# Splitting each item of the running PSUM sum into a high pass and a delayed low pass, with the ring and edge-weight waits rewritten to match

A Trainium2 kernel in raw Bass, reviewed for correctness before it was run.

## The reference

~~~python
import numpy as np
import jax
import jax.numpy as jnp
def _softmax(x, axis=-1):
    return jax.nn.softmax(x, axis=axis)
def _gelu(x):
    return jax.nn.gelu(x, approximate=True)
def _silu(x):
    return jax.nn.silu(x)
def _sigmoid(x):
    return jax.nn.sigmoid(x)
def _layernorm(x, axis=-1, eps=1e-05):
    m = jnp.mean(x, axis=axis, keepdims=True)
    v = jnp.var(x, axis=axis, keepdims=True)
    return (x - m) / jnp.sqrt(v + eps)
def _scatter_add(tgt, idx, src, axis=0):
    return tgt.at[idx].add(src)
def _segment_sum(src, seg, n):
    return jax.ops.segment_sum(src, seg, n)
kernel_name = 'mk_adj_preln_d2_adj_r2_011882'
def setup_inputs(seed: int=0):
    np.random.seed(seed)
    _w = jnp.asarray
    def _rec_inputs():
        import jax
        import jax.numpy as jnp
        _gk = jax.random.key(seed)
        x = -0.0005207 + 1.001 * jax.random.normal(jax.random.fold_in(_gk, 1), (8, 1024, 128), jnp.float32)
        _a = jax.random.bernoulli(jax.random.fold_in(_gk, 2), 0.0078125, (8, 1024, 1024))
        _a = jnp.logical_or(_a, jnp.swapaxes(_a, -1, -2))
        _a = jnp.logical_or(_a, jnp.eye(1024, dtype=bool))
        _af = _a.astype(jnp.float32)
        _af = _af * jax.random.uniform(jax.random.fold_in(_gk, 3), (8, 1024, 1024), jnp.float32, 0.05, 1)
        adj = _af
        return (x, adj)
    x, adj = _rec_inputs()
    def _L0_gnn_setup():
        import jax, jax.numpy as jnp
        import numpy as np
        key = jax.random.key(seed)
        k1, k2, k3, k4 = jax.random.split(key, 4)
        B, N, D = (8, 1024, 128)
        embeddings = jax.random.normal(k1, (B, N, D), dtype=jnp.float32)
        adjacency_matrix = jax.random.uniform(k2, (B, N, N), dtype=jnp.float32)
        cost_matrix = jax.random.uniform(k3, (B, N, N), dtype=jnp.float32)
        W = jax.random.normal(k4, (D, 2 * D), dtype=jnp.float32) * (1.0 / np.sqrt(2 * D))
        b = jnp.zeros((D,), dtype=jnp.float32)
        return {'embeddings': embeddings, 'adjacency_matrix': adjacency_matrix, 'cost_matrix': cost_matrix, 'W': W, 'b': b}
    _L0_gnn_all = _L0_gnn_setup()
    _L0_gnn_in = {k: v for k, v in _L0_gnn_all.items() if k in ('W', 'b')}
    del _L0_gnn_all
    def _L1_gnn_setup():
        import jax, jax.numpy as jnp
        import numpy as np
        EPS = 1e-12
        def _adapt_conv(h, edge_weight, W, b, is_last):
            h = h @ W + b
            norm = jnp.linalg.norm(h, axis=-1, keepdims=True)
            nh = h / jnp.maximum(norm, EPS)
            cos = jnp.einsum('bij,bkj->bik', nh, nh)
            ew = edge_weight * cos
            h = jnp.einsum('bpq,bqc->bpc', ew, h)
            if not is_last:
                h = jax.nn.relu(h)
            return h
        key = jax.random.key(seed)
        ks = jax.random.split(key, 8)
        B, N, D, H = (8, 1024, 128, 128)
        s = 1.0 / np.sqrt(D)
        return {'x': jax.random.normal(ks[0], (B, N, D), dtype=jnp.float32), 'edge_weight': jax.random.uniform(ks[1], (B, N, N), dtype=jnp.float32), 'W0': jax.random.normal(ks[2], (D, H), dtype=jnp.float32) * s, 'b0': jnp.zeros((H,), dtype=jnp.float32), 'W1': jax.random.normal(ks[3], (H, H), dtype=jnp.float32) * s, 'b1': jnp.zeros((H,), dtype=jnp.float32), 'W2': jax.random.normal(ks[4], (H, H), dtype=jnp.float32) * s, 'b2': jnp.zeros((H,), dtype=jnp.float32)}
    _L1_gnn_all = _L1_gnn_setup()
    _L1_gnn_in = {k: v for k, v in _L1_gnn_all.items() if k in ('W0', 'b0', 'W1', 'b1', 'W2', 'b2')}
    del _L1_gnn_all
    return {'x': x, 'adj': adj, 'L0_gnn_W': _L0_gnn_in['W'], 'L0_gnn_b': _L0_gnn_in['b'], 'L1_gnn_W0': _L1_gnn_in['W0'], 'L1_gnn_b0': _L1_gnn_in['b0'], 'L1_gnn_W1': _L1_gnn_in['W1'], 'L1_gnn_b1': _L1_gnn_in['b1'], 'L1_gnn_W2': _L1_gnn_in['W2'], 'L1_gnn_b2': _L1_gnn_in['b2']}
def reference(x, adj, L0_gnn_W, L0_gnn_b, L1_gnn_W0, L1_gnn_b0, L1_gnn_W1, L1_gnn_b1, L1_gnn_W2, L1_gnn_b2):
    import jax
    import jax.numpy as jnp
    def _L0_gnn_ref(embeddings, adjacency_matrix, cost_matrix, W, b):
        import jax, jax.numpy as jnp
        import numpy as np
        degree = adjacency_matrix.sum(axis=-1)[:, :, None]
        sum_neighbors = jnp.einsum('bid,bij->bjd', embeddings, cost_matrix) / degree
        concatenated = jnp.concatenate([embeddings, sum_neighbors], axis=-1)
        out = jnp.einsum('bnk,dk->bnd', concatenated, W) + b
        return jax.nn.relu(out)
    def _L1_gnn_ref(x, edge_weight, W0, b0, W1, b1, W2, b2):
        import jax, jax.numpy as jnp
        import numpy as np
        EPS = 1e-12
        def _adapt_conv(h, edge_weight, W, b, is_last):
            h = h @ W + b
            norm = jnp.linalg.norm(h, axis=-1, keepdims=True)
            nh = h / jnp.maximum(norm, EPS)
            cos = jnp.einsum('bij,bkj->bik', nh, nh)
            ew = edge_weight * cos
            h = jnp.einsum('bpq,bqc->bpc', ew, h)
            if not is_last:
                h = jax.nn.relu(h)
            return h
        params = [(W0, b0), (W1, b1), (W2, b2)]
        h = x
        n_layers = len(params)
        for i, (W, b) in enumerate(params):
            h = _adapt_conv(h, edge_weight, W, b, is_last=i == n_layers - 1)
        return h
    h = jnp.maximum(_layernorm(x, axis=-1), 0.0)
    x = x + _L0_gnn_ref(h, adj, adj, L0_gnn_W, L0_gnn_b)
    h = jnp.maximum(_layernorm(x, axis=-1), 0.0)
    x = x + _L1_gnn_ref(h, adj, L1_gnn_W0, L1_gnn_b0, L1_gnn_W1, L1_gnn_b1, L1_gnn_W2, L1_gnn_b2)
    return x
_drawn_inputs = setup_inputs
def setup_inputs(seed=0):
    import zlib
    import numpy as np
    out = dict(_drawn_inputs(seed))
    spreads = {'L0_gnn_b': (0.0, 0.1),
     'L1_gnn_b0': (0.0, 0.1),
     'L1_gnn_b1': (0.0, 0.1),
     'L1_gnn_b2': (0.0, 0.322)}
    factors = {}
    for name, (base, spread) in spreads.items():
        noise = np.random.default_rng([zlib.crc32(name.encode()), seed]).standard_normal(out[name].shape)
        drawn = base * np.exp(spread * noise) if base else spread * noise
        out[name] = jnp.asarray(drawn.astype(out[name].dtype))
    for name, factor in factors.items():
        out[name] = (out[name] * factor).astype(out[name].dtype)
    return out
~~~

## The kernel before

This version passed the check below.

~~~python
from contextlib import ExitStack
import concourse.bass as bass
from concourse import mybir
ALU = mybir.AluOpType
ACT = mybir.ActivationFunctionType
F32 = mybir.dt.float32
F32R = mybir.dt.float32r
AX = mybir.AxisListType.X
P = 128
SLOTS = 32
HI_AHEAD, LO_AHEAD, COS_AHEAD = 2, 1, 3
RING = 4
PHASE_AT = {2: 0, 1: 8, 0: 16, 3: 24}
LAG = {2: 2, 1: 1, 0: 0, 3: 2}
LN_EPS = 1e-5
NORM_EPS = 1e-12
def build(nc, x, adj, adj_t, consts, out):
    B, N, D = x.shape
    NT = N // P
    HALF = N // 2
    assert D == P and NT == 8 and SLOTS == 4 * NT and B % 2 == 0 and B > 3
    PAIRS = NT // 2
    LAST = B + 1
    ADJ_SLOT = [0, 1, 2, 3, 4, 5, 0, 1]
    PE_AT = dict(B_nhT=3, E_hT=9, E_e=10, D_H=11, D_nhT=15, A_H=17, A_nhT=25, B_z=24, B_hT=30,
                 B_H=31, C_out=31)
    DVE_AT = dict(B_make=0, B_var=1, B_nrm=2, B_low=4, E_sum=5, E_val=6, E_var=7, E_nrm=8, E_e=11,
                  D_make=12, D_var=13, D_nrm=14, D_low=18, A_make=18, A_var=20, A_nrm=23, A_low=27,
                  B_z=25, B_x1=26, B_val=27, B_var1=28, B_nrm1=29, C_out=31)
    ACT_AT = dict(B_sq=0, B_root=1, B_sta=1, B_high=3, E_sq=6, E_root=7, E_h=9, E_hT=10, D_sq=12,
                  D_root=13, D_sta=16, D_high=16, A_sq=19, A_root=20, A_sta=24, A_high=26,
                  B_sq1=27, B_root1=28, B_hT=30)
    POOL_AT = dict(B=1, E=9, D=16, A=24)
    class Cycle:
        def __init__(self, k, i=None):
            self.k, self.i = k, i
        def graph(self, lag):
            return self.k - lag + (0 if self.i is None else 2 * self.i)
        def has(self, lag):
            return 0 <= self.k - lag < B
        def next(self):
            return Cycle(self.k + 1, self.i)
    def phase_of(slot):
        return next(f for f in PHASE_AT if PHASE_AT[f] <= slot < PHASE_AT[f] + NT)
    def active(k):
        return [s for s in range(SLOTS) if 0 <= k - LAG[phase_of(s)] < B]
    def before(c, per_cycle):
        n = sum(per_cycle(k) for k in range(c.k))
        return n if c.i is None else n + 2 * per_cycle(3) * c.i
    def item(c, s):
        return before(c, lambda k: len(active(k))) + active(c.k).index(s)
    def is_cos(s):
        return phase_of(s) != 0
    def cos_item(c, s):
        return (before(c, lambda k: sum(map(is_cos, active(k))))
                + sum(is_cos(t) for t in active(c.k) if t < s))
    LO_ON_DVE = {4, 10, 11, 14, 16, 17, 20, 21, 25, 31}
    def lo_on_dve(s):
        return s in LO_ON_DVE
    def lows(c, s, dve):
        return (before(c, lambda k: sum(lo_on_dve(t) == dve for t in active(k)))
                + sum(lo_on_dve(t) == dve for t in active(c.k) if t < s))
    def phases_before(c, f):
        return (before(c, lambda k: len(active(k)) // NT)
                + sum(c.has(LAG[g]) for g in PHASE_AT if PHASE_AT[g] < PHASE_AT[f]))
    JOBS = [("E", 0), ("D", 2), ("A", 1)]
    SPLITS = [("B", 1), ("E", 0), ("D", 2), ("A", 1)]
    NHTS = [("B", 1), ("D", 2), ("A", 1)]
    STAGES = [("B_nhT", 1), ("E_hT", 0), ("E_e", 0), ("D_H", 2), ("D_nhT", 2), ("A_H", 1),
              ("B_z", 0), ("A_nhT", 1), ("B_hT", 0), ("C_out", 2), ("B_H", 0)]
    def nth(events, c, name):
        n = before(c, lambda k: sum(0 <= k - lag < B for _, lag in events))
        for e, lag in events:
            if e == name:
                return n
            n = n + int(c.has(lag))
        return n
    ctx = ExitStack()
    with ctx:
        def sb(name, shape, dt=F32):
            return ctx.enter_context(nc.sbuf_tensor(name, shape, dt))
        def sem(name):
            return ctx.enter_context(nc.semaphore(name))
        adj_sb = sb("adj_sb", [P, max(ADJ_SLOT) + 1, N])
        adjt_sb = [sb(f"adjt_sb{p}", [P, NT, N]) for p in range(2)]
        ew = sb("ew", [P, 2, N])
        mov_hi = sb("mov_hi", [P, RING, N], F32R)
        mov_lo = sb("mov_lo", [P, RING, N], F32R)
        sta_hi = [sb(f"sta_hi{i}", [P, N], F32R) for i in range(2)]
        sta_lo = [sb(f"sta_lo{i}", [P, N], F32R) for i in range(2)]
        nht_hi = [sb(f"nht_hi{i}", [P, N], F32R) for i in range(2)]
        nht_lo = [sb(f"nht_lo{i}", [P, N], F32R) for i in range(2)]
        x_sb = sb("x_sb", [P, NT, D])
        x1_sb = sb("x1_sb", [P, NT, D])
        park = [sb(f"park{p}", [P, NT, D]) for p in range(2)]
        yt = sb("yt", [P, N])
        val = [sb(f"val{i}", [P, NT, D]) for i in range(2)]
        scr = [sb(f"scr{i}", [P, NT, D]) for i in range(2)]
        e_sb = sb("e_sb", [P, NT, D])
        cst = sb("cst", [P, consts.shape[1]])
        deg = sb("deg", [P, NT])
        rdeg = sb("rdeg", [P, NT])
        rsum, ssum, var, root, inv, est, rstd = (
            [sb(f"{name}{i}", [P, NT]) for i in range(2)]
            for name in ("rsum", "ssum", "var", "root", "inv", "est", "rstd"))
        w = [cst[:, i * D:(i + 1) * D] for i in range(3)]
        wa_t, wb_t = cst[:, 3 * D:4 * D], cst[:, 4 * D:5 * D]
        bias = [cst[:, (5 + i) * D:(6 + i) * D].unsqueeze(1).to_broadcast([P, NT, D]) for i in range(3)]
        bias_l0 = cst[:, 8 * D:9 * D].unsqueeze(1).to_broadcast([P, NT, D])
        ident = cst[:, 9 * D:10 * D]
        gram = ctx.enter_context(nc.psum_tensor("gram", [P, 2, N], F32))
        ysum = ctx.enter_context(nc.psum_tensor("ysum", [P, N], F32))
        stage = ctx.enter_context(nc.psum_tensor("stage", [P, NT, D], F32))
        const_in = sem("const_in")
        x_in = sem("x_in")
        adj_in = [sem(f"adj_in{g}") for g in range(PAIRS)]
        adjt_in = [[sem(f"adjt_in{p}_{g}") for g in range(PAIRS)] for p in range(2)]
        parked = sem("parked")
        out_done = sem("out_done")
        cos_done = sem("cos_done")
        ew_done = sem("ew_done")
        hi_done = sem("hi_done")
        lo_dve = sem("lo_dve")
        lo_pool = sem("lo_pool")
        item_done = sem("item_done")
        y_read = sem("y_read")
        stage_full = sem("stage_full")
        stage_read = sem("stage_read")
        def by_set(name):
            return [sem(f"{name}{i}") for i in range(2)]
        rsum_done = by_set("rsum_done")
        centred = by_set("centred")
        sq_done = by_set("sq_done")
        ss_done = by_set("ss_done")
        var_done = by_set("var_done")
        root_done = by_set("root_done")
        newton = by_set("newton")
        nrm_done = by_set("nrm_done")
        sta_hi_done = sem("sta_hi_done")
        sta_lo_done = sem("sta_lo_done")
        nht_hi_done = sem("nht_hi_done")
        h_done = sem("h_done")
        rdeg_done = sem("rdeg_done")
        ze_done = sem("ze_done")
        x1_done = sem("x1_done")
        def tiles(ap):
            return ap.rearrange("p (t d) -> p t d", t=NT)
        def flat(buf):
            return buf[:, :, :].rearrange("p t d -> p (t d)")
        def rows(dram, b):
            return dram[b].rearrange("(t p) d -> p t d", p=P)
        def run(eng, cycle):
            for k in (0, 1):
                cycle(Cycle(k))
            with eng.Fori(0, (B - 2) // 2) as i:
                for k in (2, 3):
                    cycle(Cycle(k, i))
            for k in range(B, LAST + 1):
                cycle(Cycle(k))
        def at(c, s):
            c, s = (c, s) if s < SLOTS else (c.next(), s - SLOTS)
            return (c, s) if s in active(c.k) else None
        block = ctx.enter_context(nc.Block())
        @block.sync
        def _(sp):
            sp.dma_start(cst[:, :], consts[:, :]).then_inc(const_in, 16)
            def cycle(c):
                if c.has(0):
                    b = c.graph(0)
                    if c.k > 0:
                        sp.wait_ge(x1_done, b)
                    sp.dma_start(x_sb[:, :, :], rows(x, b)).then_inc(x_in, 16)
                    if c.k > 0:
                        sp.wait_ge(item_done, item_end(c))
                    for g in range(PAIRS):
                        first = ADJ_SLOT[2 * g]
                        if first in ADJ_SLOT[:2 * g]:
                            at_slot = PHASE_AT[0] + ADJ_SLOT.index(first) + 1
                            sp.wait_ge(lo_dve, lows(c, at_slot, True) + 1)
                        sp.dma_start(adj_sb[:, first:first + 2, :],
                                     rows(adj, b)[:, 2 * g:2 * g + 2, :]).then_inc(adj_in[g], 16)
                    for g in range(PAIRS):
                        if c.has(2):
                            sp.wait_ge(ew_done, cos_item(c, PHASE_AT[3] + 2 * g + 1) + 1)
                        sp.dma_start(adjt_sb[c.k % 2][:, 2 * g:2 * g + 2, :],
                                     rows(adj_t, b)[:, 2 * g:2 * g + 2, :]).then_inc(adjt_in[c.k % 2][g], 16)
                if c.has(2):
                    sp.wait_ge(stage_read, nth(STAGES, c, "C_out") + 1)
                    sp.dma_start(rows(out, c.graph(2)), park[c.k % 2][:, :, :]).then_inc(out_done, 16)
                if c.has(0):
                    if c.has(2):
                        sp.wait_ge(out_done, 16 * (c.graph(2) + 1))
                    else:
                        sp.wait_ge(x1_done, c.graph(0) + 1)
                    sp.dma_start(park[c.k % 2][:, :, :], x1_sb[:, :, :]).then_inc(parked, 16)
            def item_end(c):
                return before(c, lambda k: len(active(k)))
            run(sp, cycle)
            sp.wait_ge(out_done, 16 * B)
        @block.tensor
        def _(pe):
            def cosines(now, c, s):
                q, f = s % NT, phase_of(s)
                hi, lo = nht_hi[f % 2], nht_lo[f % 2]
                n = cos_item(c, s)
                if q == 0:
                    made = {2: "A_nhT", 1: "B_nhT", 3: "D_nhT"}[f]
                    pe.wait_ge(stage_read, nth(STAGES, now if f == 2 else c, made) + 1)
                if not (c.i is None and n < 2):
                    pe.wait_ge(ew_done, n - 1)
                cols = slice(q * P, (q + 1) * P)
                for sta, mov, first, last in ((lo, hi, True, False), (hi, lo, False, False), (hi, hi, False, True)):
                    for h in range(2):
                        part = slice(h * HALF, (h + 1) * HALF)
                        mm = nc.tensor.matmul(gram[:, q % 2, part], sta[:, cols], mov[:, part],
                                              start=first, stop=last)
                mm.then_inc(cos_done, 1)
            def sum_item(c, s):
                q, f = s % NT, phase_of(s)
                hi, lo = sta_hi[f % 2], sta_lo[f % 2]
                if q == 0:
                    n = {2: nth(SPLITS, c, "B"), 1: nth(SPLITS, c, "B") + 1,
                         0: nth(SPLITS, c, "E") + 1, 3: nth(SPLITS, c, "D") + 1}[f]
                    pe.wait_ge(sta_hi_done, n)
                    pe.wait_ge(sta_lo_done, n)
                    if not (c.i is None and phases_before(c, f) == 0):
                        pe.wait_ge(y_read, phases_before(c, f))
                cols = slice(q * P, (q + 1) * P)
                pe.wait_ge(hi_done, item(c, s) + 1)
                for sta, mov in ((hi, mov_hi), (lo, mov_hi), (hi, mov_lo)):
                    if mov is mov_lo:
                        dve = lo_on_dve(s)
                        pe.wait_ge(lo_dve if dve else lo_pool, lows(c, s, dve) + 1)
                    for h in range(2):
                        part = slice(h * HALF, (h + 1) * HALF)
                        mm = nc.tensor.matmul(ysum[:, part], sta[:, cols], mov[:, q % RING, part],
                                              start=(q == 0 and sta is hi and mov is mov_hi),
                                              stop=(q == NT - 1 and mov is mov_lo))
                mm.then_inc(item_done, 1)
            def stage_free(c, name):
                n = nth(STAGES, c, name)
                if not (c.i is None and n == 0):
                    pe.wait_ge(stage_read, n)
            def rows_times(ft, weights):
                for t in range(NT):
                    mm = nc.tensor.matmul(stage[:, t, :], ft[:, t * P:(t + 1) * P], weights,
                                          start=True, stop=True)
                mm.then_inc(stage_full, 1)
            def transposes(src):
                for t in range(NT):
                    mm = nc.tensor.transpose(stage[:, t, :], src(t), ident)
                mm.then_inc(stage_full, 1)
            def cycle(c):
                for s in range(SLOTS):
                    if at(c, s):
                        sum_item(c, s)
                    if (ahead := at(c, s + COS_AHEAD)) and is_cos(ahead[1]):
                        cosines(c, *ahead)
                    if s == PE_AT["B_nhT"] and c.has(1):
                        stage_free(c, "B_nhT")
                        pe.wait_ge(nrm_done[1], 2 * c.graph(1) + 2)
                        transposes(lambda t: scr[1][:, t, :])
                    if s == PE_AT["E_hT"] and c.has(0):
                        stage_free(c, "E_hT")
                        pe.wait_ge(h_done, c.graph(0) + 1)
                        transposes(lambda t: val[0][:, t, :])
                    if s == PE_AT["E_e"] and c.has(0):
                        stage_free(c, "E_e")
                        rows_times(flat(e_sb), wa_t)
                    if s == PE_AT["D_H"] and c.has(2):
                        stage_free(c, "D_H")
                        pe.wait_ge(y_read, phases_before(c, 1))
                        rows_times(yt[:, :], w[2])
                    if s == PE_AT["D_nhT"] and c.has(2):
                        stage_free(c, "D_nhT")
                        pe.wait_ge(nrm_done[0], nth(JOBS, c, "D") + 1)
                        transposes(lambda t: scr[0][:, t, :])
                    if s == PE_AT["A_H"] and c.has(1):
                        stage_free(c, "A_H")
                        pe.wait_ge(y_read, phases_before(c, 0))
                        rows_times(yt[:, :], w[1])
                    if s == PE_AT["B_z"] and c.has(0):
                        stage_free(c, "B_z")
                        pe.wait_ge(y_read, phases_before(c, 3))
                        rows_times(yt[:, :], wb_t)
                    if s == PE_AT["A_nhT"] and c.has(1):
                        stage_free(c, "A_nhT")
                        pe.wait_ge(nrm_done[0], nth(JOBS, c, "A") + 1)
                        transposes(lambda t: scr[0][:, t, :])
                    if s == PE_AT["B_hT"] and c.has(0):
                        stage_free(c, "B_hT")
                        pe.wait_ge(nrm_done[1], 2 * c.graph(0) + 1)
                        transposes(lambda t: scr[1][:, t, :])
                    if s == PE_AT["C_out"] and c.has(2):
                        stage_free(c, "C_out")
                        pe.wait_ge(y_read, phases_before(c, 3) + 1)
                        transposes(lambda t: yt[:, t * P:(t + 1) * P])
                    if s == PE_AT["B_H"] and c.has(0):
                        stage_free(c, "B_H")
                        rows_times(flat(e_sb), w[0])
            pe.wait_ge(const_in, 16)
            run(pe, cycle)
        @block.vector
        def _(dve):
            def times_adj(c, s):
                q, f = s % NT, phase_of(s)
                parity = (c.k - LAG[f]) % 2
                if f == 1 and q % 2 == 0:
                    dve.wait_ge(adjt_in[parity][q // 2],
                                16 * ((c.k - 1) // 2 + 1 + (0 if c.i is None else c.i)))
                dve.wait_ge(cos_done, cos_item(c, s) + 1)
                if not (c.i is None and cos_item(c, s) < 2):
                    dve.wait_ge(hi_done, item(c, s) - 1)
                    order = active(c.k)
                    pos = order.index(s)
                    for on_dve, done in ((False, lo_pool), (True, lo_dve)):
                        dve.wait_ge(done, lows(c, order[pos - 1], on_dve) if pos > 0 else
                                    lows(c, s, on_dve) - (lo_on_dve(active(c.k - 1)[-1]) == on_dve))
                nc.vector.tensor_tensor(ew[:, q % 2, :], adjt_sb[parity][:, q, :], gram[:, q % 2, :],
                                        ALU.mult).then_inc(ew_done, 1)
            def low_part(c, s):
                q = s % NT
                n = item(c, s)
                dve.wait_ge(hi_done, n + 1)
                if not (c.i is None and n < RING):
                    dve.wait_ge(item_done, n - RING + 1)
                src = ew[:, q % 2, :] if is_cos(s) else adj_sb[:, ADJ_SLOT[q], :]
                nc.vector.tensor_tensor(mov_lo[:, q % RING, :], src, mov_hi[:, q % RING, :].bitcast(F32),
                                        ALU.subtract).then_inc(lo_dve, 1)
            def bc(ap):
                return ap.unsqueeze(2).to_broadcast([P, NT, D])
            def val_free(c, splits):
                if not (c.i is None and splits == 0):
                    dve.wait_ge(sta_hi_done, splits)
                    dve.wait_ge(sta_lo_done, splits)
            def row_sums(i, n, src):
                nc.vector.tensor_reduce(rsum[i][:, :], src[:, :, :], AX, ALU.add).then_inc(rsum_done[i], 1)
            def centre(i, n, src):
                dve.wait_ge(rsum_done[i], n)
                nc.vector.scalar_tensor_tensor(out=val[i][:, :, :], in0=bc(rsum[i][:, :]), scalar=-1.0 / D,
                                               in1=src[:, :, :], op0=ALU.mult, op1=ALU.add)\
                    .then_inc(centred[i], 1)
            def variance(i, n, layernorm):
                dve.wait_ge(sq_done[i], n)
                nc.vector.tensor_reduce(ssum[i][:, :], scr[i][:, :, :], AX, ALU.add).then_inc(ss_done[i], 1)
                dve.wait_ge(ss_done[i], n)
                if layernorm:
                    nc.vector.tensor_scalar(var[i][:, :], ssum[i][:, :], 1.0 / D, LN_EPS, ALU.mult,
                                            ALU.add).then_inc(var_done[i], 1)
                else:
                    nc.vector.tensor_scalar(var[i][:, :], ssum[i][:, :], NORM_EPS * NORM_EPS, None,
                                            ALU.max).then_inc(var_done[i], 1)
            def normalise(i, n):
                dve.wait_ge(root_done[i], n)
                nc.vector.reciprocal(inv[i][:, :], root[i][:, :]).then_inc(newton[i], 1)
                dve.wait_ge(newton[i], 4 * n - 3)
                nc.vector.tensor_tensor(est[i][:, :], inv[i][:, :], var[i][:, :], ALU.mult).then_inc(newton[i], 1)
                dve.wait_ge(newton[i], 4 * n - 2)
                nc.vector.tensor_tensor(inv[i][:, :], est[i][:, :], root[i][:, :], ALU.add).then_inc(newton[i], 1)
                dve.wait_ge(newton[i], 4 * n - 1)
                nc.vector.reciprocal(rstd[i][:, :], inv[i][:, :]).then_inc(newton[i], 1)
                dve.wait_ge(newton[i], 4 * n)
                nc.vector.scalar_tensor_tensor(out=scr[i][:, :, :], in0=val[i][:, :, :], scalar=2.0,
                                               in1=bc(rstd[i][:, :]), op0=ALU.mult, op1=ALU.mult)\
                    .then_inc(nrm_done[i], 1)
            def make_h(c, stage_name, i, b):
                dve.wait_ge(stage_full, nth(STAGES, c, stage_name) + 1)
                nc.vector.tensor_tensor(val[i][:, :, :], stage[:, :, :], b, ALU.add).then_inc(stage_read, 1)
            def nht_low(c, stage_name, name, i):
                dve.wait_ge(nht_hi_done, nth(NHTS, c, name) + 1)
                nc.vector.tensor_tensor(tiles(nht_lo[i][:, :]), stage[:, :, :],
                                        tiles(nht_hi[i][:, :]).bitcast(F32), ALU.subtract)\
                    .then_inc(stage_read, 1)
            def cycle(c):
                for s in range(SLOTS):
                    if (ahead := at(c, s + HI_AHEAD)) and is_cos(ahead[1]):
                        times_adj(*ahead)
                    if (ahead := at(c, s + LO_AHEAD)) and lo_on_dve(ahead[1]):
                        low_part(*ahead)
                    if s == DVE_AT["B_make"] and c.has(1):
                        n = prior_stages(c)
                        dve.wait_ge(stage_full, n)
                        nc.vector.tensor_tensor(val[1][:, :, :], stage[:, :, :], bias[0],
                                                ALU.add).then_inc(stage_read, 1)
                    if s == DVE_AT["B_var"] and c.has(1):
                        variance(1, 2 * c.graph(1) + 2, False)
                    if s == DVE_AT["B_nrm"] and c.has(1):
                        normalise(1, 2 * c.graph(1) + 2)
                    if s == DVE_AT["B_low"] and c.has(1):
                        nht_low(c, "B_nhT", "B", 1)
                    if s == DVE_AT["E_sum"] and c.has(0):
                        dve.wait_ge(x_in, 16 * (c.graph(0) + 1))
                        row_sums(0, c.graph(0) + 1, x_sb)
                    if s == DVE_AT["E_val"] and c.has(0):
                        val_free(c, nth(SPLITS, c, "E"))
                        centre(0, c.graph(0) + 1, x_sb)
                    if s == DVE_AT["E_var"] and c.has(0):
                        variance(0, nth(JOBS, c, "E") + 1, True)
                    if s == DVE_AT["E_nrm"] and c.has(0):
                        normalise(0, nth(JOBS, c, "E") + 1)
                    if s == DVE_AT["E_e"] and c.has(0):
                        dve.wait_ge(stage_full, nth(STAGES, c, "E_e") + 1)
                        nc.vector.tensor_tensor(e_sb[:, :, :], stage[:, :, :], bias_l0,
                                                ALU.add).then_inc(stage_read, 1)
                    if s == DVE_AT["D_make"] and c.has(2):
                        val_free(c, nth(SPLITS, c, "D"))
                        make_h(c, "D_H", 0, bias[2])
                    if s == DVE_AT["D_var"] and c.has(2):
                        variance(0, nth(JOBS, c, "D") + 1, False)
                    if s == DVE_AT["D_nrm"] and c.has(2):
                        normalise(0, nth(JOBS, c, "D") + 1)
                    if s == DVE_AT["D_low"] and c.has(2):
                        nht_low(c, "D_nhT", "D", 1)
                    if s == DVE_AT["A_make"] and c.has(1):
                        val_free(c, nth(SPLITS, c, "A"))
                        make_h(c, "A_H", 0, bias[1])
                    if s == DVE_AT["A_var"] and c.has(1):
                        variance(0, nth(JOBS, c, "A") + 1, False)
                    if s == DVE_AT["A_nrm"] and c.has(1):
                        normalise(0, nth(JOBS, c, "A") + 1)
                    if s == DVE_AT["A_low"] and c.has(1):
                        nht_low(c, "A_nhT", "A", 0)
                    if s == DVE_AT["B_z"] and c.has(0):
                        b = c.graph(0)
                        dve.wait_ge(y_read, phases_before(c, 3))
                        nc.vector.reciprocal(rdeg[:, :], deg[:, :]).then_inc(rdeg_done, 1)
                        dve.wait_ge(rdeg_done, b + 1)
                        dve.wait_ge(stage_full, nth(STAGES, c, "B_z") + 1)
                        nc.vector.tensor_tensor(scr[1][:, :, :], stage[:, :, :], bc(rdeg[:, :]), ALU.mult)\
                            .then_inc(stage_read, 1)
                        dve.wait_ge(stage_read, nth(STAGES, c, "B_z") + 1)
                        nc.vector.tensor_tensor(scr[1][:, :, :], scr[1][:, :, :], e_sb[:, :, :],
                                                ALU.add).then_inc(ze_done, 1)
                    if s == DVE_AT["B_x1"] and c.has(0):
                        b = c.graph(0)
                        dve.wait_ge(ze_done, b + 1)
                        if c.k > 0:
                            dve.wait_ge(parked, 16 * b)
                        nc.vector.scalar_tensor_tensor(out=x1_sb[:, :, :], in0=scr[1][:, :, :], scalar=0.0,
                                                       in1=x_sb[:, :, :], op0=ALU.max,
                                                       op1=ALU.add).then_inc(x1_done, 1)
                        dve.wait_ge(x1_done, b + 1)
                        row_sums(1, b + 1, x1_sb)
                    if s == DVE_AT["B_val"] and c.has(0):
                        if c.has(1):
                            val_free(c, nth(SPLITS, c, "B") + 1)
                        centre(1, c.graph(0) + 1, x1_sb)
                    if s == DVE_AT["B_var1"] and c.has(0):
                        variance(1, 2 * c.graph(0) + 1, True)
                    if s == DVE_AT["B_nrm1"] and c.has(0):
                        normalise(1, 2 * c.graph(0) + 1)
                    if s == DVE_AT["C_out"] and c.has(2):
                        b = c.graph(2)
                        dve.wait_ge(parked, 16 * (b + 1))
                        dve.wait_ge(stage_full, nth(STAGES, c, "C_out") + 1)
                        nc.vector.tensor_tensor(park[c.k % 2][:, :, :], stage[:, :, :],
                                                park[c.k % 2][:, :, :], ALU.add)\
                            .then_inc(stage_read, 1)
            def prior_stages(c):
                return before(c, lambda k: sum(0 <= k - lag < B for _, lag in STAGES))
            dve.wait_ge(const_in, 16)
            run(dve, cycle)
        @block.scalar
        def _(act):
            def high_part(c, s):
                q, n = s % NT, item(c, s)
                if is_cos(s):
                    act.wait_ge(ew_done, cos_item(c, s) + 1)
                    src = ew[:, q % 2, :]
                else:
                    if q % 2 == 0:
                        act.wait_ge(adj_in[q // 2], 16 * (c.graph(0) + 1))
                    src = adj_sb[:, ADJ_SLOT[q], :]
                if not (c.i is None and n < RING):
                    act.wait_ge(item_done, n - RING + 1)
                if is_cos(s):
                    nc.scalar.activation(mov_hi[:, q % RING, :], src, ACT.Copy).then_inc(hi_done, 1)
                else:
                    nc.scalar.activation(mov_hi[:, q % RING, :], src, ACT.Identity,
                                         accum_out=deg[:, q:q + 1]).then_inc(hi_done, 1)
            def read_sum(c, f):
                s = PHASE_AT[f] + NT - 1
                act.wait_ge(item_done, item(c, s) + 1)
                prior = {2: "E_hT", 1: "A_H", 0: "B_z", 3: "C_out"}[f]
                n = nth(STAGES, c, prior)
                if not (c.i is None and n == 0):
                    act.wait_ge(stage_full, n)
                nc.scalar.activation(yt[:, :], ysum[:, :], ACT.Relu if f in (1, 2) else ACT.Copy)\
                    .then_inc(y_read, 1)
            def squares(i, read):
                if read is not None:
                    act.wait_ge(stage_full, read)
                nc.scalar.activation(scr[i][:, :, :], val[i][:, :, :], ACT.Square).then_inc(sq_done[i], 1)
            def square_root(i, n):
                act.wait_ge(var_done[i], n)
                nc.scalar.activation(root[i][:, :], var[i][:, :], ACT.Sqrt).then_inc(root_done[i], 1)
            def sta_high(i, v, n):
                if n is not None:
                    act.wait_ge(item_done, n)
                nc.scalar.activation(tiles(sta_hi[i][:, :]), val[v][:, :, :], ACT.Copy).then_inc(sta_hi_done, 1)
            def nht_high(c, stage_name, i):
                act.wait_ge(stage_full, nth(STAGES, c, stage_name) + 1)
                nc.scalar.activation(tiles(nht_hi[i][:, :]), stage[:, :, :], ACT.Copy).then_inc(nht_hi_done, 1)
            def cycle(c):
                for s in range(SLOTS):
                    if ahead := at(c, s + HI_AHEAD):
                        high_part(*ahead)
                    if s == NT - 1 and c.has(2):
                        read_sum(c, 2)
                    if s == 2 * NT - 1 and c.has(1):
                        read_sum(c, 1)
                    if s == 3 * NT - 1 and c.has(0):
                        read_sum(c, 0)
                    if s == 4 * NT - 1 and c.has(2):
                        read_sum(c, 3)
                    if s == ACT_AT["B_sq"] and c.has(1):
                        n = before(c, lambda k: sum(0 <= k - lag < B for _, lag in STAGES))
                        act.wait_ge(stage_read, n)
                        squares(1, None)
                    if s == ACT_AT["B_root"] and c.has(1):
                        square_root(1, 2 * c.graph(1) + 2)
                    if s == ACT_AT["B_sta"] and c.has(1):
                        sta_high(1, 1, items_before(c))
                    if s == ACT_AT["B_high"] and c.has(1):
                        nht_high(c, "B_nhT", 1)
                    if s == ACT_AT["E_sq"] and c.has(0):
                        act.wait_ge(centred[0], c.graph(0) + 1)
                        squares(0, nth(STAGES, c, "E_hT") if c.k > 0 else None)
                    if s == ACT_AT["E_root"] and c.has(0):
                        square_root(0, nth(JOBS, c, "E") + 1)
                    if s == ACT_AT["E_h"] and c.has(0):
                        act.wait_ge(nrm_done[0], nth(JOBS, c, "E") + 1)
                        nc.scalar.activation(val[0][:, :, :], scr[0][:, :, :], ACT.Relu).then_inc(h_done, 1)
                        act.wait_ge(h_done, c.graph(0) + 1)
                        sta_high(0, 0, item(c, 7) + 1 if c.has(2) else items_before(c) if c.k > 0 else None)
                    if s == ACT_AT["E_hT"] and c.has(0):
                        act.wait_ge(stage_full, nth(STAGES, c, "E_hT") + 1)
                        nc.scalar.activation(e_sb[:, :, :], stage[:, :, :], ACT.Copy).then_inc(stage_read, 1)
                    if s == ACT_AT["D_sq"] and c.has(2):
                        act.wait_ge(stage_read, nth(STAGES, c, "D_H") + 1)
                        squares(0, nth(STAGES, c, "D_H"))
                    if s == ACT_AT["D_root"] and c.has(2):
                        square_root(0, nth(JOBS, c, "D") + 1)
                    if s == ACT_AT["D_sta"] and c.has(2):
                        sta_high(1, 0, item(c, 15) + 1 if c.has(1) else item(c, 7) + 1)
                    if s == ACT_AT["D_high"] and c.has(2):
                        nht_high(c, "D_nhT", 1)
                    if s == ACT_AT["A_sq"] and c.has(1):
                        act.wait_ge(stage_read, nth(STAGES, c, "A_H") + 1)
                        squares(0, nth(STAGES, c, "A_H"))
                    if s == ACT_AT["A_root"] and c.has(1):
                        square_root(0, nth(JOBS, c, "A") + 1)
                    if s == ACT_AT["A_sta"] and c.has(1):
                        sta_high(0, 0, item(c, 23) + 1 if c.has(0) else item(c, 15) + 1)
                    if s == ACT_AT["A_high"] and c.has(1):
                        nht_high(c, "A_nhT", 0)
                    if s == ACT_AT["B_sq1"] and c.has(0):
                        act.wait_ge(centred[1], c.graph(0) + 1)
                        squares(1, nth(STAGES, c, "B_z"))
                    if s == ACT_AT["B_root1"] and c.has(0):
                        square_root(1, 2 * c.graph(0) + 1)
                    if s == ACT_AT["B_hT"] and c.has(0):
                        act.wait_ge(stage_full, nth(STAGES, c, "B_hT") + 1)
                        nc.scalar.activation(e_sb[:, :, :], stage[:, :, :], ACT.Relu).then_inc(stage_read, 1)
            def items_before(c):
                return before(c, lambda k: len(active(k)))
            run(act, cycle)
        @block.gpsimd
        def _(pool):
            def low_part(c, s):
                q, n = s % NT, item(c, s)
                pool.wait_ge(hi_done, n + 1)
                if not (c.i is None and n < RING):
                    pool.wait_ge(item_done, n - RING + 1)
                src = ew[:, q % 2, :] if is_cos(s) else adj_sb[:, ADJ_SLOT[q], :]
                nc.gpsimd.tensor_tensor(mov_lo[:, q % RING, :], src, mov_hi[:, q % RING, :].bitcast(F32),
                                        ALU.subtract).then_inc(lo_pool, 1)
            def sta_low(c, i, name):
                v = 1 if name == "B" else 0
                pool.wait_ge(sta_hi_done, nth(SPLITS, c, name) + 1)
                nc.gpsimd.tensor_tensor(tiles(sta_lo[i][:, :]), val[v][:, :, :],
                                        tiles(sta_hi[i][:, :]).bitcast(F32), ALU.subtract)\
                    .then_inc(sta_lo_done, 1)
            def cycle(c):
                for s in range(SLOTS):
                    if (ahead := at(c, s + LO_AHEAD)) and not lo_on_dve(ahead[1]):
                        low_part(*ahead)
                    if s == POOL_AT["B"] and c.has(1):
                        sta_low(c, 1, "B")
                    if s == POOL_AT["E"] and c.has(0):
                        sta_low(c, 0, "E")
                    if s == POOL_AT["D"] and c.has(2):
                        sta_low(c, 1, "D")
                    if s == POOL_AT["A"] and c.has(1):
                        sta_low(c, 0, "A")
            run(pool, cycle)
def kernel(x, adj, L0_gnn_W, L0_gnn_b, L1_gnn_W0, L1_gnn_b0, L1_gnn_W1, L1_gnn_b1, L1_gnn_W2, L1_gnn_b2):
    import numpy as np
    import concourse.bacc as bacc
    from concourse.bass_utils import run_bass_kernel_spmd
    nc = bacc.Bacc("TRN2", target_bir_lowering=False, num_devices=1)
    x, adj, W = np.asarray(x), np.asarray(adj), np.asarray(L0_gnn_W)
    D = x.shape[2]
    consts = np.concatenate(
        [np.asarray(L1_gnn_W0), np.asarray(L1_gnn_W1), np.asarray(L1_gnn_W2), W[:, :D].T, W[:, D:].T]
        + [np.repeat(np.asarray(b)[None, :], P, axis=0) for b in (L1_gnn_b0, L1_gnn_b1, L1_gnn_b2, L0_gnn_b)]
        + [np.eye(P, dtype=np.float32)], axis=1)
    arrays = {
        "in_x": np.ascontiguousarray(x),
        "in_adj": np.ascontiguousarray(adj),
        "in_adj_t": np.ascontiguousarray(adj.transpose(0, 2, 1)),
        "in_consts": np.ascontiguousarray(consts),
    }
    args = [nc.dram_tensor(n, a.shape, mybir.dt.from_np(a.dtype), kind="ExternalInput").ap()
            for n, a in arrays.items()]
    out = nc.dram_tensor("out", x.shape, F32, kind="ExternalOutput").ap()
    build(nc, *args, out)
    r = run_bass_kernel_spmd(nc, [arrays], core_ids=[0])
    return r.results[0]["out"]
~~~

## The change

The change lets TensorE start on an item as soon as its high part is ready, instead of stalling on the low-part subtraction. The four `mov_hi` matmuls go first, and the two `mov_lo` matmuls run after the next item's high pass. A new semaphore, `hi_summed`, frees a `mov_hi` ring slot as soon as its matmuls are done, with direct waits on the low part where nothing else implies it. From the third cosine item of a cycle on, `times_adj` now waits only for the low part of the item that last used its `ew` buffer.

~~~diff
--- before.py
+++ after.py
@@ -59,8 +59,11 @@
         return s in LO_ON_DVE
     def lows(c, s, dve):
         return (before(c, lambda k: sum(lo_on_dve(t) == dve for t in active(k)))
                 + sum(lo_on_dve(t) == dve for t in active(c.k) if t < s))
+    def wait_low(eng, c, s):
+        dve = lo_on_dve(s)
+        eng.wait_ge(lo_sem[dve], lows(c, s, dve) + 1)
     def phases_before(c, f):
         return (before(c, lambda k: len(active(k)) // NT)
                 + sum(c.has(LAG[g]) for g in PHASE_AT if PHASE_AT[g] < PHASE_AT[f]))
     JOBS = [("E", 0), ("D", 2), ("A", 1)]
@@ -121,8 +124,10 @@
         ew_done = sem("ew_done")
         hi_done = sem("hi_done")
         lo_dve = sem("lo_dve")
         lo_pool = sem("lo_pool")
+        lo_sem = {True: lo_dve, False: lo_pool}
+        hi_summed = sem("hi_summed")
         item_done = sem("item_done")
         y_read = sem("y_read")
         stage_full = sem("stage_full")
         stage_read = sem("stage_read")
@@ -214,29 +219,32 @@
                         part = slice(h * HALF, (h + 1) * HALF)
                         mm = nc.tensor.matmul(gram[:, q % 2, part], sta[:, cols], mov[:, part],
                                               start=first, stop=last)
                 mm.then_inc(cos_done, 1)
-            def sum_item(c, s):
+            def sum_high(c, s):
                 q, f = s % NT, phase_of(s)
-                hi, lo = sta_hi[f % 2], sta_lo[f % 2]
                 if q == 0:
                     n = {2: nth(SPLITS, c, "B"), 1: nth(SPLITS, c, "B") + 1,
                          0: nth(SPLITS, c, "E") + 1, 3: nth(SPLITS, c, "D") + 1}[f]
                     pe.wait_ge(sta_hi_done, n)
                     pe.wait_ge(sta_lo_done, n)
                     if not (c.i is None and phases_before(c, f) == 0):
                         pe.wait_ge(y_read, phases_before(c, f))
-                cols = slice(q * P, (q + 1) * P)
                 pe.wait_ge(hi_done, item(c, s) + 1)
-                for sta, mov in ((hi, mov_hi), (lo, mov_hi), (hi, mov_lo)):
-                    if mov is mov_lo:
-                        dve = lo_on_dve(s)
-                        pe.wait_ge(lo_dve if dve else lo_pool, lows(c, s, dve) + 1)
+                for sta in (sta_hi[f % 2], sta_lo[f % 2]):
                     for h in range(2):
                         part = slice(h * HALF, (h + 1) * HALF)
-                        mm = nc.tensor.matmul(ysum[:, part], sta[:, cols], mov[:, q % RING, part],
-                                              start=(q == 0 and sta is hi and mov is mov_hi),
-                                              stop=(q == NT - 1 and mov is mov_lo))
+                        mm = nc.tensor.matmul(ysum[:, part], sta[:, q * P:(q + 1) * P],
+                                              mov_hi[:, q % RING, part],
+                                              start=(q == 0 and sta is sta_hi[f % 2]), stop=False)
+                mm.then_inc(hi_summed, 1)
+            def sum_low(c, s):
+                q, f = s % NT, phase_of(s)
+                wait_low(pe, c, s)
+                for h in range(2):
+                    part = slice(h * HALF, (h + 1) * HALF)
+                    mm = nc.tensor.matmul(ysum[:, part], sta_hi[f % 2][:, q * P:(q + 1) * P],
+                                          mov_lo[:, q % RING, part], start=False, stop=(q == NT - 1))
                 mm.then_inc(item_done, 1)
             def stage_free(c, name):
                 n = nth(STAGES, c, name)
                 if not (c.i is None and n == 0):
@@ -252,9 +260,13 @@
                 mm.then_inc(stage_full, 1)
             def cycle(c):
                 for s in range(SLOTS):
                     if at(c, s):
-                        sum_item(c, s)
+                        sum_high(c, s)
+                        if s % NT > 0:
+                            sum_low(c, s - 1)
+                        if s % NT == NT - 1:
+                            sum_low(c, s)
                     if (ahead := at(c, s + COS_AHEAD)) and is_cos(ahead[1]):
                         cosines(c, *ahead)
                     if s == PE_AT["B_nhT"] and c.has(1):
                         stage_free(c, "B_nhT")
@@ -308,15 +320,15 @@
                 if f == 1 and q % 2 == 0:
                     dve.wait_ge(adjt_in[parity][q // 2],
                                 16 * ((c.k - 1) // 2 + 1 + (0 if c.i is None else c.i)))
                 dve.wait_ge(cos_done, cos_item(c, s) + 1)
-                if not (c.i is None and cos_item(c, s) < 2):
-                    dve.wait_ge(hi_done, item(c, s) - 1)
-                    order = active(c.k)
-                    pos = order.index(s)
+                before_s = [t for t in active(c.k) if is_cos(t) and t < s]
+                if len(before_s) >= 2:
+                    wait_low(dve, c, before_s[-2])
+                elif not (c.i is None and cos_item(c, s) < 2):
                     for on_dve, done in ((False, lo_pool), (True, lo_dve)):
-                        dve.wait_ge(done, lows(c, order[pos - 1], on_dve) if pos > 0 else
-                                    lows(c, s, on_dve) - (lo_on_dve(active(c.k - 1)[-1]) == on_dve))
+                        of_last = 0 if before_s else int(lo_on_dve(SLOTS - 1) == on_dve)
+                        dve.wait_ge(done, lows(c, 0, on_dve) - of_last)
                 nc.vector.tensor_tensor(ew[:, q % 2, :], adjt_sb[parity][:, q, :], gram[:, q % 2, :],
                                         ALU.mult).then_inc(ew_done, 1)
             def low_part(c, s):
                 q = s % NT
@@ -471,9 +483,15 @@
                     if q % 2 == 0:
                         act.wait_ge(adj_in[q // 2], 16 * (c.graph(0) + 1))
                     src = adj_sb[:, ADJ_SLOT[q], :]
                 if not (c.i is None and n < RING):
-                    act.wait_ge(item_done, n - RING + 1)
+                    act.wait_ge(hi_summed, n - RING + 1)
+                    pos = active(c.k).index(s)
+                    old = active(c.k)[pos - RING] if pos >= RING else None
+                    if c.k == 1 and pos < RING:
+                        wait_low(act, Cycle(0), active(0)[pos - RING])
+                    elif old is not None and not (is_cos(s) and is_cos(old)):
+                        wait_low(act, c, old)
                 if is_cos(s):
                     nc.scalar.activation(mov_hi[:, q % RING, :], src, ACT.Copy).then_inc(hi_done, 1)
                 else:
                     nc.scalar.activation(mov_hi[:, q % RING, :], src, ACT.Identity,
~~~

## The check

The check is the build for the chip, then a run in the instruction-level simulator with its race detector on. The run must end, and the outputs must be finite and agree with the reference within bounds. The ways it can end:

A. it passes
B. a data race: two accesses to the same memory (SBUF, PSUM or DRAM) that nothing orders, a PSUM bank conflict among them
C. a semaphore race: a wait that different increments can meet, or an increment or clear that is not ordered with a wait and can change what the wait sees
D. deadlock or hang: instructions wait on each other for ever, whether the build finds the cycle, the simulator stops, or the run times out
E. NaN or inf turns up in an output or on the way
F. wrong values: finite, but they differ from the reference by more than the check allows
G. a read of memory that was never written or still holds another tile's data, or an access out of bounds
H. the build refuses the kernel: no space, an operand or instruction that the hardware rules do not allow, or a check of the builder such as low-precision accumulation
I. the chip stops the program with an error

## The review, before the run

**`mov_hi` ring.** ScalarE writes slot n%4. The previous occupant, item n-4, was read by PE and by a low subtraction on VectorE or GpSimd.
- PE reads: `act.wait_ge(hi_summed, n - RING + 1)`. The increment sits on the last of the four matmuls, and the Trainium skill's TensorE page says matmuls complete in program order.
- Low reads are no longer implied by that wait, so this is the riskiest part. Cases by cycle:
  - k=0, slots 20–23: old items 16–19 are not cosine items, so `wait_low(act, c, old)` runs.
  - k=1, slots 8–11: `active(0)[pos - RING]` gives 20–23, waited explicitly.
  - Slots 16–23 wait explicitly on 12–19; slots 24–27 wait on 20–23 when phase 0 is active.
  - Cosine after cosine has no direct wait. `ew_done(s)` follows `times_adj(s-2)`, which waited for low(s-4). Slot 8: `times_adj(6)` waited for low(4).
  - k=8, slots 24–27 follow 12–15: `times_adj(24)` waits for 14 and `times_adj(25)` for 15; 12 and 13 were waited earlier. k=9 works likewise with 4–7.
  - Cycle start, slots 0–3: `times_adj(0)` waits for all Pool lows and all VectorE lows but one; `times_adj(1)` waits for all. Old 28, 29 and 30 are Pool items; old 31 is needed only at slot 3.
  - k=2 is odd, because the preceding items are k=1 slots 20–23. The VectorE count is 4+7=11. Slot 0 waits for 10, which covers 20; slot 1 waits for 11, which covers 21. Items 22 and 23 are Pool items, all waited.

**`ew`.** The writer of slot s must follow high(s-2) and low(s-2) in cosine order. `before_s[-2]` gives 14 for slot 24 and 15 for slot 25 (6 and 7 in k=9). The dropped `hi_done` wait is implied, since every low part waits `hi_done, n + 1`. Slots 8 and 9 of k=1 are first uses. `times_adj(next, 0)` is emitted before `low_part(31)` on VectorE, and `of_last` subtracts exactly that increment, so VectorE does not wait on itself.

**`mov_lo` and stationary buffers.** `item_done` now comes from `sum_low`, still once per item and in order. `sta_high` and `read_sum` wait for the last item of a phase, whose low pass is issued in its own slot. No low pass crosses a phase.

**PSUM.** `start` is set only on the first `sta_hi` pass of q=0, once per 512-column half, and each half is one bank. The PSUM page of the skill says later matmuls without that flag accumulate. The `y_read` wait precedes that start; `stop` is on the last low pass. `gram` and `stage` ordering is unchanged.

**Deadlock.** `item_done` of slot m now also needs PE's jobs at slot m and `sum_high(m+1)`. VectorE at slot d, doing low(d+1), therefore needs PE jobs up to d-3. Cosine slots already needed d-2 through `cos_done`. The tight place is phase 0: low(21) at VectorE slot 20 needs item 17, hence `A_H` at PE 17, hence `D_low` at VectorE 18, which is earlier. At slot 18 `D_low` precedes `A_make`. Pool jobs 9 and 16 depend on ScalarE slots 9 and 16, neither of which waits on a later Pool low.

**Semaphores.** `hi_summed`, `lo_dve` and `lo_pool` each have a single incrementing engine. Loop-carried values use the existing `before` formula; look-ahead `Cycle(4, i)` agrees with the next trip, and for i=2 it touches only the first slots of k=8.

**Other state.** `deg` is still ordered by `y_read`. `adj_sb` reloads still wait on `item_done` or the low of slot 17. Shapes and dtypes are the same. Only the accumulation order changes, which is rounding.

Least trust: the implicit low-read ordering of `mov_hi` for cosine items across the cycle boundary, especially k=1 to k=2. The counts close it.

Chances: A 90, B 4, C 1, D 3, E 0.3, F 0.7, G 0.3, H 0.5, I 0.2.

Forecast: A.

## The result

The version passed the check.

## An earlier try

An earlier version of this change failed with a data race:

~~~text
RaceCondition: Single-core race (core 0)
WRITE(mov_hi) without proper synchronization with prior op READ(mov_hi) which is DVE instruction #11, but this WRITE is only synchronized with DVE instructions through #9.
Prior Instruction I-2905 : DVE TensorTensor wait:S[hi_done]>=1 out=[dt.float32r@mov_lo_set:[[4096, 128], [1, 1024]]] in=[dt.float32@adj_sb_set:[[6144, 128], [1, 1024]], dt.float32@mov_hi_set:[[4096, 128], [1, 1024]]] op=AluOpType.subtract  update:S[lo_dve]++1
Current Instruction I-4464 : ACT Activation wait:S[hi_summed]>=1 out=[dt.float32r@mov_hi_set:[[4096, 128], [1, 1024]], dt.float32@deg_set+4:[[8, 128], [1, 1]]] in=[dt.float32@adj_sb_set+4096:[[6144, 128], [1, 1024]], 0, 1, 0] func=ActivationFunctionType.Identity  update:S[hi_done]++1
~~~

From that version to this one:

~~~diff
--- before.py
+++ after.py
@@ -60,6 +60,9 @@
     def lows(c, s, dve):
         return (before(c, lambda k: sum(lo_on_dve(t) == dve for t in active(k)))
                 + sum(lo_on_dve(t) == dve for t in active(c.k) if t < s))
+    def wait_low(eng, c, s):
+        dve = lo_on_dve(s)
+        eng.wait_ge(lo_sem[dve], lows(c, s, dve) + 1)
     def phases_before(c, f):
         return (before(c, lambda k: len(active(k)) // NT)
                 + sum(c.has(LAG[g]) for g in PHASE_AT if PHASE_AT[g] < PHASE_AT[f]))
@@ -122,6 +125,7 @@
         hi_done = sem("hi_done")
         lo_dve = sem("lo_dve")
         lo_pool = sem("lo_pool")
+        lo_sem = {True: lo_dve, False: lo_pool}
         hi_summed = sem("hi_summed")
         item_done = sem("item_done")
         y_read = sem("y_read")
@@ -234,8 +238,8 @@
                                               start=(q == 0 and sta is sta_hi[f % 2]), stop=False)
                 mm.then_inc(hi_summed, 1)
             def sum_low(c, s):
-                q, f, dve = s % NT, phase_of(s), lo_on_dve(s)
-                pe.wait_ge(lo_dve if dve else lo_pool, lows(c, s, dve) + 1)
+                q, f = s % NT, phase_of(s)
+                wait_low(pe, c, s)
                 for h in range(2):
                     part = slice(h * HALF, (h + 1) * HALF)
                     mm = nc.tensor.matmul(ysum[:, part], sta_hi[f % 2][:, q * P:(q + 1) * P],
@@ -317,13 +321,13 @@
                     dve.wait_ge(adjt_in[parity][q // 2],
                                 16 * ((c.k - 1) // 2 + 1 + (0 if c.i is None else c.i)))
                 dve.wait_ge(cos_done, cos_item(c, s) + 1)
-                if not (c.i is None and cos_item(c, s) < 2):
-                    dve.wait_ge(hi_done, item(c, s) - 1)
-                    order = active(c.k)
-                    pos = order.index(s)
+                before_s = [t for t in active(c.k) if is_cos(t) and t < s]
+                if len(before_s) >= 2:
+                    wait_low(dve, c, before_s[-2])
+                elif not (c.i is None and cos_item(c, s) < 2):
                     for on_dve, done in ((False, lo_pool), (True, lo_dve)):
-                        dve.wait_ge(done, lows(c, order[pos - 1], on_dve) if pos > 0 else
-                                    lows(c, s, on_dve) - (lo_on_dve(active(c.k - 1)[-1]) == on_dve))
+                        of_last = 0 if before_s else int(lo_on_dve(SLOTS - 1) == on_dve)
+                        dve.wait_ge(done, lows(c, 0, on_dve) - of_last)
                 nc.vector.tensor_tensor(ew[:, q % 2, :], adjt_sb[parity][:, q, :], gram[:, q % 2, :],
                                         ALU.mult).then_inc(ew_done, 1)
             def low_part(c, s):
@@ -481,6 +485,12 @@
                     src = adj_sb[:, ADJ_SLOT[q], :]
                 if not (c.i is None and n < RING):
                     act.wait_ge(hi_summed, n - RING + 1)
+                    pos = active(c.k).index(s)
+                    old = active(c.k)[pos - RING] if pos >= RING else None
+                    if c.k == 1 and pos < RING:
+                        wait_low(act, Cycle(0), active(0)[pos - RING])
+                    elif old is not None and not (is_cos(s) and is_cos(old)):
+                        wait_low(act, c, old)
                 if is_cos(s):
                     nc.scalar.activation(mov_hi[:, q % RING, :], src, ACT.Copy).then_inc(hi_done, 1)
                 else:
~~~

## Which parts matter

Each of these was run through the same check:

- the change without its part at lines 312 to 475 (from `if not (c.i is None and cos_item(c, s) < 2):`) of the kernel before: passed the check

## Why

Before the change, one wait guarded reuse of a `mov_hi` ring slot: `act.wait_ge(item_done, n - RING + 1)`. `sum_item` waited for the item's low part before it incremented `item_done`. So that wait covered TensorE's reads and also the VectorE or GpSimd subtraction that reads `mov_hi`. The new `hi_summed` is incremented after the four `mov_hi` matmuls and, for that item, covers only TensorE's reads.

**The earlier try.** It had `hi_summed` without the low waits, and it raced. The report's offsets count out to cycle 0. The prior VectorE op reads slot 0 of `adj_sb` and of `mov_hi` after `hi_done>=1`, so it is low(16), item 0. The ScalarE write has `deg_set+4` and `hi_summed>=1`, so it is high(20), item 4. Both low(16) and the `mov_hi` matmuls of item 0 wait for `hi_done>=1`, and neither waits for the other.

In this version slot 20 has `pos` 4 and `old` 16. `wait_low(act, c, old)` becomes `lo_dve >= 1`, and low(16) is the first VectorE low of all. Cycle 0 has no cosine items, so the rewritten `times_adj` cannot be what closed this race. The `high_part` wait did.

**Where `wait_low(act, c, old)` does not run.**
- *Cosine after cosine in one cycle.* `ew_done` for item s implies that `times_adj` ran two cosines earlier. `wait_low(dve, c, before_s[-2])` there waited for the low part four cosines before s, which is `old`.
- *Cycle 1, slots 8 to 11.* The old items are 20 to 23. `times_adj` for slots 8 and 9 has `cos_item` below 2 and waits for no low part. The branch `c.k == 1 and pos < RING` supplies the wait.
- *Cycle start from cycle 2 on.* `times_adj` for slot 0 waits for every GpSimd low and all but one VectorE low. Slot 1 waits for all of them. Old 28 to 30 are GpSimd items, and old 31 is needed only at slot 3. In cycle 2 the old items are 20 to 23: the VectorE total is 4 + 7 = 11, slot 0 waits for 10 (low(20) done), and slot 1 for 11 (low(21) done).

**`of_last`.** In VectorE's order at slot 30, `times_adj` for the next slot 0 comes first and `low_part` of slot 31 second. Without the subtraction VectorE would wait for its own later increment for ever (not run).

**`ew`.** Each low part waits `hi_done, n + 1`, so waiting for the low part of the last user also covers ScalarE's read. That is why the dropped `hi_done` wait is not missed.

**End of a phase.** In TensorE's order, `sum_low` of the phase's last item comes in its own slot, before `sum_high` of the next q = 0. That `sum_high` waits for `y_read`, and `read_sum` waits for the last `item_done`. Had the last low pass been delayed by one slot like the others, TensorE would wait at `y_read` for its own later increment (not run). The same order keeps all low terms ahead of the next `start=True`.

**The part left out.** With lines 312 to 475 as before, ScalarE waits on `item_done` again, `times_adj` keeps its old waits, and nothing waits on `hi_summed`. That passed. So the TensorE split with its counts passes the check by itself, and the earlier race came from loosening the ring wait.

**Not settled.** No run separates the `times_adj` rewrite from the `high_part` waits, and no run drops the `c.k == 1` branch alone. The earlier run reports one race, so it does not tell whether cosine items raced there too.

## On a chip

Freeing the ring on `hi_summed` relies on matmuls completing in program order, which the Trainium skill's TensorE page states, so the simulator pass and that page agree here. Whether the chip rounds float32r as the simulator does in the high and low split rests on nothing shown, and no run shown tells whether the earlier start of the high pass saves time.

## The review in hindsight

The review was right, and the deciding step was to name what the new wait no longer gives: "Low reads are no longer implied by that wait, so this is the riskiest part." It then listed the ring reuse case by case. Its first case, "k=0, slots 20–23: old items 16–19 are not cosine items, so `wait_low(act, c, old)` runs", is the place where the earlier try raced.

It also worked out the odd boundary, where `of_last` assumes slot 31 was last though cycle 1 ends at slot 23, with the counts 10 and 11 against lows 20 and 21. Its deadlock argument placed `A_H` and `D_low` in code order before it called the chain safe. No real flaw shows in the steps that carried the forecast.

## What to carry to other kernels

When a wait is moved to an earlier semaphore, list every reader that the old semaphore covered through its own waits. Here `item_done` had also covered a VectorE or GpSimd subtraction, and the try that forgot it raced on the first reuse of the ring. Then check each kind of reuse by itself (same phase type, change of type, first cycles, cycle boundary), since a wait that another chain implies in one kind may be missing in the next.
